# A change to a kernel

A Trainium2 kernel in raw Bass. Each change is traced through the code before it is run; then its result is given, and at the end why.

## The inputs

From the reference program:

~~~python
kernel_name = 'mk_hybrid_d1_jaxref_r8_fc5d6f'
~~~

The reference program's inputs, by name, type and shape:

~~~text
L0_attn_a_x: float32 [1, 2048, 128]
L0_attn_a_adaptive_scale: float32 [16]
L0_attn_a_Wq: float32 [1024, 128]
L0_attn_a_bq: float32 [1024]
L0_attn_a_Wk: float32 [1024, 128]
L0_attn_a_bk: float32 [1024]
L0_attn_a_Wv: float32 [1024, 128]
L0_attn_a_bv: float32 [1024]
L0_attn_a_Wo: float32 [128, 1024]
L0_attn_a_bo: float32 [128]
L0_attn_a_gamma: float32 [128]
L0_attn_a_beta: float32 [128]
L0_attn_b_w_aq: float32 [128, 8, 128]
L0_attn_b_w_ak: float32 [128, 8, 128]
L0_attn_b_w_av: float32 [128, 8, 128]
L0_attn_b_w_ao: float32 [8, 128, 128]
L0_ffn_W1: float32 [128, 512]
L0_ffn_b1: float32 [512]
L0_ffn_W2: float32 [512, 128]
L0_ffn_b2: float32 [128]
~~~

## The kernel

This version passes the check below. Parts that the changes do not touch are left out, as marked.

~~~python
from contextlib import ExitStack
import numpy as np
import concourse.bass as bass
from concourse import mybir
F32 = mybir.dt.float32
F32R = mybir.dt.float32r
F16 = mybir.dt.float16
I32 = mybir.dt.int32
ALU = mybir.AluOpType
ACT = mybir.ActivationFunctionType
X_AXIS = mybir.AxisListType.X
P = 128
T = 2048
D = 128
TILES = T // P
BLK = 512
BLOCKS = T // BLK
BT = BLK // P
EPS = 1e-5
HA, DA = 16, 64
SCALE_A = DA ** -0.5
ITER_A = HA // 2
UNITS_A = 2 * BLOCKS
STEPS_A = TILES // 2
G_A = UNITS_A * STEPS_A
# ... lines 26 to 33 stand in the diff
V1_AT = 2
V2_AT = V1_AT + DA
VCOL = V2_AT + DA
HB, DB = 8, 128
V1B_AT = 2
# ... lines 39 to 45 left out
SLOTS_B = 4
# ... lines 47 to 52 left out
ROW_UNIT = 2.0 ** 15
LIFT_B = float(np.log(2.0 ** 4))
OUT_A = 3 * HB
SCALES_B = 3 * HB + 1
def steps_b(qb):
    return BT * (qb + 1)
# ... lines 59 to 70 stand in the diff
        items += [("turned",)] if step == 3 else [("output",)] if step == 7 else []
    if not (last and hs == 1) and qb < 3 and step in HEAD_STEPS:
        part = HEAD_STEPS.index(step)
        items += [("project", 2 * qb + part)] if qb < 2 else [("values", part)]
    return items
# ... lines 76 to 83 left out
def plan_items_b():
    names = {"P": "project", "V": "values"}
    counts, items = {}, {}
    for qb, steps in enumerate(PLAN_B):
        for step, words in enumerate(steps):
# ... lines 89 to 105 left out
def ring_items_b(ul, step, first, last):
    hs, qb = divmod(ul, BLOCKS)
    items = []
    for item in ITEMS_OF_PLAN_B[qb, step]:
# ... lines 110 to 112 left out
        if item[0] in ("turned", "output") and first and ul == 0:
# ... lines 114 to 119 left out
    hs, qb = divmod(ul, BLOCKS)
    return (hs + (target < qb)) * BLOCKS + target
def count_items(items_of, units, steps_of, last=False):
    return sum(len(items_of(ul, s, False, last)) for ul in range(units) for s in range(steps_of(ul)))
# ... lines 124 to 126 left out
ROWS_LEAD = BLOCKS + 16
# ... lines 128 to 135 left out
def number_items_a():
    table, n = {}, LEAD_A
    for it in range(ITER_A):
        for ul in range(UNITS_A):
            for step in range(STEPS_A):
                items = ring_items_a(ul, step, it == 0, it == ITER_A - 1)
# ... lines 142 to 145 left out
ITEMS_A = number_items_a()
# ... lines 147 to 151 left out
PLACES_B = [(it, ul, step) for it in range(ITER_B) for ul in range(UNITS_B) for step in range(steps_b(ul % BLOCKS))]
def number_items_b():
    items_at, rows_of, values_of, n = {}, {0: ROWS_LEAD_B, 1: LEAD_B - 1}, {0: VALUES_AT[BLOCKS - 1]}, LEAD_B
    for g, (it, ul, step) in enumerate(PLACES_B):
        items_at[g] = []
        for item in ring_items_b(ul, step, it == 0, it == ITER_B - 1):
# ... lines 158 to 164 left out
ITEMS_B, ROWS_OF_B, VALUES_OF_B, END_B = number_items_b()
# ... lines 166 to 174 left out
    it, ul, step = PLACES_B[g - delay]
    return [(it * 2 + ul // BLOCKS, n, item[1]) for n, item in ITEMS_B[g - delay] if item[0] == "project"]
def build(nc, x, adaptive_scale, Wq, bq, Wk, bk, Wv, bv, Wo, bo, gamma, beta,
          w_aq, w_ak, w_av, w_ao, W1, b1, W2, b2, rope_cos, rope_sin, out):
    ctx = ExitStack()
    with ctx:
        def sb(name, shape, dt=F32):
            return ctx.enter_context(nc.sbuf_tensor(name, shape, dt))
        def pb(name, shape):
            return ctx.enter_context(nc.psum_tensor(name, shape, F32))
        def sem(name):
            return ctx.enter_context(nc.semaphore(name))
# ... lines 187 to 204 left out
        WOH = sb("WOH", [P, 8, D], F16)
        WOL = sb("WOL", [P, 8, D], F16)
# ... lines 207 to 210 left out
        HS = sb("HS", [P, BLOCKS, BLK], F16)
        LS = sb("LS", [P, BLOCKS, BLK], F16)
# ... lines 213 to 223 left out
        lifts = sb("lifts", [P, HA])
# ... lines 225 to 232 left out
        rowmask = sb("rowmask", [BT, BT, P])
# ... lines 234 to 253 left out
        vdown = sb("vdown", [P, 1])
        KH16, KL16, QH16, QL16 = ([sb(f"{name}16_{i}", [P, T], F16) for i in range(2)]
                                  for name in ("KH", "KL", "QH", "QL"))
        mask_ident = sb("mask_ident", [P, P], F16)
        later_keys = sb("later_keys", [P, P], F16)
# ... lines 259 to 264 stand in the diff
        braw = F[0:HA, 1, 0:P]
        sraw = F[:, 1, P:P + HA]
        WH, WL = (SHARED[:, i * HA * WCOL // 2:(i + 1) * HA * WCOL // 2].bitcast(F16).rearrange(
            "p (h c) -> p h c", c=WCOL) for i in range(2))
        QKB = SHARED[:, HA * WCOL:HA * WCOL + HA]
# ... lines 270 to 272 left out
        XH, XL = XNT[:, 0:T // 2].bitcast(F16), XNT[:, T // 2:T].bitcast(F16)
# ... lines 274 to 279 left out
        PA = PAB[:, 0:half_ab].bitcast(F16).rearrange("p (s q) -> p s q", s=SLOTS_A)
        PB = PAB[:, half_ab:2 * half_ab].bitcast(F16).rearrange("p (s q) -> p s q", s=SLOTS_A)
# ... lines 282 to 286 left out
        PAH = PBUF[:, 0:2 * BLK].bitcast(F16).rearrange("p (s q) -> p s q", s=SLOTS_B)
        PAL = PBUF[:, 2 * BLK:4 * BLK].bitcast(F16).rearrange("p (s q) -> p s q", s=SLOTS_B)
# ... lines 289 to 296 left out
        ST = [pb(f"ST{i}", [P, 2 * BLK]) for i in range(2)]
        RING = [pb(f"RING{i}", [P, BLK]) for i in range(2)]
        OO = pb("OO", [P, 2 * BLK])
        O = [OO[:, 0:BLK], OO[:, BLK:2 * BLK]]
        RING3 = [RING[0], RING[1], O[1]]
        QUARTER = [ST[i // 2][:, (i % 2) * BLK:(i % 2 + 1) * BLK] for i in range(4)]
        SB = [QUARTER[0], QUARTER[1]]
        OB = [(O[0], QUARTER[2]), (O[1], QUARTER[2])]
# ... lines 305 to 343 left out
        vscale_ready = sem("vscale_ready")
        wt_act = sem("wt_act")
        wt_dve = sem("wt_dve")
        ones_set = sem("ones_set")
# ... lines 348 to 353 stand in the diff
        wl_ready = sem("wl_ready")
        wv_high = sem("wv_high")
        wv_ready = sem("wv_ready")
        bv_ready = sem("bv_ready")
# ... lines 358 to 369 left out
        def phase(n):
            s = Phase()
            s.ring_put = sem(f"ring_put_{n}")
            s.ring_taken = sem(f"ring_taken_{n}")
# ... lines 374 to 377 left out
            s.scores = sem(f"scores_{n}")
            s.exps = sem(f"exps_{n}")
# ... lines 380 to 383 left out
        sa, sbb = phase("a"), phase("b")
        def wait(eng, s, value):
            if not isinstance(value, int) or value > 0:
                eng.wait_ge(s, value)
        def move_queries(eng, hs, blk):
            q = slice(blk * BLK, (blk + 1) * BLK)
            high, low = HS[:, blk, :], LS[:, blk, :]
            for dst, src in ((QL16[hs][0:DA, q], high[0:DA, :]), (QL16[hs][DA:P, q], low[0:DA, :]),
                             (QH16[hs][DA:P, q], high[0:DA, :])):
                eng.dma_start(dst, src).then_inc(parts_moved[blk], 16)
        def move_keys(eng, hs, blk, moved):
# ... lines 395 to 401 stand in the diff
        def _(sp):
            xin = x[0].rearrange("(t p) c -> p t c", p=P)
            for b in range(BLOCKS):
                sp.dma_start(X[:, b * BT:(b + 1) * BT, :], xin[:, b * BT:(b + 1) * BT, :]).then_inc(x_in[b], 16)
            sp.dma_start(wqk_raw[0:DA, :, :], Wq.rearrange("(h d) c -> d h c", d=DA)).then_inc(w_in, 16)
            sp.dma_start(wqk_raw[DA:P, :, :], Wk.rearrange("(h d) c -> d h c", d=DA)).then_inc(w_in, 16)
            sp.dma_start(braw[:, 0:DA], bq.rearrange("(h d) -> h d", d=DA)).then_inc(w_in, 16)
            sp.dma_start(braw[:, DA:P], bk.rearrange("(h d) -> h d", d=DA)).then_inc(w_in, 16)
            sp.dma_start(sraw, adaptive_scale.partition_broadcast(P)).then_inc(w_in, 16)
            sp.dma_start(wv_raw, Wv.rearrange("(j p) c -> p j c", p=P)).then_inc(vw_in, 16)
            sp.dma_start(wo_raw, Wo.rearrange("p (j c) -> p j c", c=P)).then_inc(vw_in, 16)
            sp.dma_start(bv_col[:, :], bv.rearrange("(j p) -> p j", p=P), allow_slow_non_contiguous=True
                         ).then_inc(vw_in, 16)
            for dst, src in ((bo_b, bo), (gamma_b, gamma), (beta_b, beta), (b2_b, b2)):
                sp.dma_start(dst[:, :], src.partition_broadcast(P)).then_inc(c_in, 16)
            sp.dma_start(b1c[:, :], b1.rearrange("(j p) -> p j", p=P), allow_slow_non_contiguous=True
                         ).then_inc(fw_in, 16)
            sp.dma_start(W1s[:, :], W1).then_inc(fw_in, 16)
            sp.dma_start(W2s[:, :, :], W2.rearrange("(j p) n -> p j n", p=P)).then_inc(fw_in, 16)
            wait(sp, wt_put, 8)
            sp.dma_start(WQKB[:, :, 0, :], w_aq).then_inc(bweights, 16)
            sp.dma_start(WQKB[:, :, 1, :], w_ak).then_inc(bweights, 16)
# ... lines 424 to 429 stand in the diff
            for blk in range(1, BLOCKS):
# ... lines 431 to 436 stand in the diff
                        wait(sp, sa.scores, head * BLOCKS * STEPS_A)
                        move_keys(sp, (head + 1) % 2, item[1], parts_moved)
                        move_queries(sp, (head + 1) % 2, item[1])
            wait(sp, sa.ring_taken, END_A)
            sp.dma_start(COS, rope_cos).then_inc(bweights, 16)
            sp.dma_start(SIN, rope_sin).then_inc(bweights, 16)
            sp.dma_start(WAO, w_ao.rearrange("h d m -> d h m")).then_inc(bweights, 16)
            oout = out[0].rearrange("(t p) c -> p t c", p=P)
            for b in range(BLOCKS):
                wait(sp, x_ready, BLOCKS + b + 1)
                sp.dma_start(oout[:, b * BT:(b + 1) * BT, :], X[:, b * BT:(b + 1) * BT, :]).then_inc(out_done, 16)
            wait(sp, out_done, 16 * BLOCKS)
        @block.gpsimd
        def _(pool):
            tick = [0]
            def link(ins):
                tick[0] += 1
                ins.then_inc(pchain, 1)
                pool.wait_ge(pchain, tick[0])
            link(pool.memset(ident[:, :], 0.0))
            pool.affine_select(out=ident[:, :], in_=ident[:, :], compare_op=ALU.not_equal, fill=1.0, base=0,
                               pattern=[[-1, P]], channel_multiplier=1).then_inc(consts, 1)
            link(pool.memset(mask_raw, 0.0))
            pool.affine_select(out=mask_raw[:, 0, :], in_=mask_raw[:, 0, :], compare_op=ALU.is_ge, fill=MASKED,
                               base=0, pattern=[[-1, P]], channel_multiplier=1)
            pool.affine_select(out=mask_raw[:, 1, :], in_=mask_raw[:, 1, :], compare_op=ALU.is_ge, fill=MASKED,
                               base=0, pattern=[[1, P]], channel_multiplier=-1).then_inc(consts, 1)
            link(pool.memset(rowmask[:, :, :], 0.0))
# ... lines 465 to 475 stand in the diff
                pool.wait_ge(wh_ready, i + 1)
                pool.tensor_tensor(WL[:, i * 4:i * 4 + 4, 0:P], w_scaled[:, i * 4:i * 4 + 4, :],
                                   WH[:, i * 4:i * 4 + 4, 0:P], ALU.subtract).then_inc(wl_ready, 1)
            pool.wait_ge(vw_in, 48)
            pool.wait_ge(vscale_ready, 2)
            pool.wait_ge(qk_summed, 2)
            pool.tensor_tensor(bv_wide, bv_col[:, :].unsqueeze(2).broadcast_to((P, 8, P)),
                               vup[:, 0:1].unsqueeze(2).broadcast_to((P, 8, P)), ALU.mult).then_inc(bv_ready, 1)
            def p_low(step, g):
                pool.wait_ge(sa.exps, g + 1)
                wait(pool, sa.pv, g - SLOTS_A + 1)
# ... lines 487 to 491 left out
            pool.tensor_tensor(XN[:, :, :], XN[:, :, :], bo_b[:, :].unsqueeze(1).broadcast_to((P, TILES, D)),
                               ALU.add).then_inc(xbo, 1)
            pool.tensor_tensor(X[:, :, :], X[:, :, :], beta_b[:, :].unsqueeze(1).broadcast_to((P, TILES, D)),
                               ALU.add).then_inc(xbo, 1)
# ... lines 496 to 498 left out
            def scale_weights_b(head):
# ... lines 500 to 503 left out
                at = 2 * HB + head
                pool.tensor_tensor(wb_tmp[:, head % 2, 2 * DB:3 * DB], WVB[:, head, :],
                                   b_up[:, at:at + 1].broadcast_to((P, DB)), ALU.mult).then_inc(wb_put, 1)
# ... lines 507 to 520 left out
            def add_b2(r, b):
                pool.wait_ge(xn_ready, (1 + 2 * r) * BLOCKS + b + 1)
                a = X[:, b * BT:(b + 1) * BT, :]
                pool.tensor_tensor(a, a, b2_b[:, :].unsqueeze(1).broadcast_to((P, BT, D)), ALU.add).then_inc(xb2, 1)
            half = DB // 2
            pool.wait_ge(wb_low, 1)
            for part, src in enumerate((WHB, WLB)):
                two = src[:, 0, 0:2 * DB].rearrange("p (a c) -> p a c", c=DB)
                pool.tensor_copy(swapped_b[:, part, :, 0:half], two[:, :, half:DB])
                pool.tensor_copy(swapped_b[:, part, :, half:DB], two[:, :, 0:half]).then_inc(swapped_ready, 1)
            for b in range(BLOCKS):
                add_b2(0, b)
            def rope_sum_b(j, item, f, swap):
                pool.wait_ge(sbb.ring_taken, item + 1)
                pool.tensor_tensor(f, f, swap, ALU.add).then_inc(sbb.rope_summed, 1)
            def low_b(hs, j, index, f):
                q = slice(j // 2 * BLK, (j // 2 + 1) * BLK)
                high, low = ((QH16, QL16), (KH16, KL16))[j % 2]
# ... lines 539 to 549 left out
            for g, (it, ul, step) in enumerate(PLACES_B):
                c0 = max(0, step - BT * (ul % BLOCKS)) * P
                pool.wait_ge(sbb.exps, g + 1)
                wait(pool, sbb.pv, g - SLOTS_B + 1)
# ... lines 554 to 567 left out
        def _(act):
# ... lines 569 to 723 left out
            for g, (it, ul, step) in enumerate(PLACES_B):
# ... lines 725 to 728 left out
                wait(act, p_low_ready_b, g - PR_SLOTS_B + 1)
                act.wait_ge(sbb.scores, g + 1)
                act.activation(PRB[g % PR_SLOTS_B][:, c0:BLK], SB[g % 2][:, c0:BLK], ACT.Exp, scale=scale)
                wait(act, sbb.pv, g - SLOTS_B + 1)
                act.activation(PAH[:, g % SLOTS_B, c0:BLK], SB[g % 2][:, c0:BLK], ACT.Exp, scale=scale
                               ).then_inc(sbb.exps, 1)
# ... lines 735 to 756 left out
        def _(dve):
            tick = [0]
            def link(ins):
                ins.then_inc(chain, 1)
                tick[0] += 1
                dve.wait_ge(chain, tick[0])
# ... lines 763 to 769 left out
            def normalise(n, b, src=X, signal=xn_ready):
                slot = n % SLOTS_LN
                dve.wait_ge(std_ready, n + 1)
                dve.reciprocal(rstd[:, slot, :], std[:, slot, :]).then_inc(rstd_ready, 1)
                dve.wait_ge(rstd_ready, n + 1)
                for i in range(BT):
                    ins = dve.tensor_scalar(XN[:, b * BT + i, :], src[:, b * BT + i, :], meanvar[:, slot, i, 0:1],
                                            rstd[:, slot, i:i + 1], ALU.subtract, ALU.mult)
# ... lines 778 to 783 stand in the diff
            ins.then_inc(zeros_set, 1)
            def scale_and_shift(n):
                slot = n % SLOTS_LN
                dve.wait_ge(std_ready, n + 1)
                dve.reciprocal(rstd[:, slot, :], std[:, slot, :]).then_inc(rstd_ready, 1)
                dve.wait_ge(rstd_ready, n + 1)
                dve.scalar_tensor_tensor(shift[:, slot, :], meanvar[:, slot, :, 0], -1.0, rstd[:, slot, :],
                                         ALU.mult, ALU.mult).then_inc(shift_ready, 1)
# ... lines 792 to 840 left out
            dve.tensor_reduce(vsum[:, :], PR[:, 0, :], X_AXIS, ALU.add).then_inc(vsum_ready, 1)
            def power_of_two():
# ... lines 843 to 846 left out
                dve.tensor_scalar(vup[:, :].bitcast(I32), vexp[:, :].bitcast(I32), -1.0, float(204 << 23),
                                  ALU.mult, ALU.add).then_inc(vscale_ready, 1)
                dve.tensor_scalar(vdown[:, :].bitcast(I32), vexp[:, :].bitcast(I32), 1.0, float(50 << 23),
                                  ALU.mult, ALU.add).then_inc(vscale_ready, 1)
            def low_block(count, b, bank):
                dve.wait_ge(xh_ready, count)
                q = slice(b * BLK, (b + 1) * BLK)
                dve.tensor_tensor(XL[:, q], bank[:, :], XH[:, q], ALU.subtract).then_inc(xnt_ready, 1)
            scale_heads()
            for i in range(4):
                dve.wait_ge(wt_put, i + 1)
                dve.tensor_tensor(w_scaled[:, i * 4:i * 4 + 4, :].rearrange("p h (a c) -> p h a c", c=DA),
                                  QUARTER[i].rearrange("p (h a c) -> p h a c", a=2, c=DA),
                                  qk_table[:, i * 4:i * 4 + 4, :].unsqueeze(3).broadcast_to((P, 4, 2, DA)),
                                  ALU.mult).then_inc(wt_dve, 1)
            power_of_two()
# ... lines 863 to 870 stand in the diff
                                         ALU.add, ALU.subtract).then_inc(sa.ring_taken, 1)
            def take_values_a(hs, half, bank, item):
                dve.wait_ge(sa.ring_put, item + 1)
                vp = VP[:, hs, half * 8:half * 8 + 8, :]
                vf = bank[:, :].rearrange("p (t c) -> p t c", c=DA)
                link(dve.tensor_copy(vp[:, :, V1_AT:V2_AT], vf))
                dve.tensor_tensor(vp[:, :, V2_AT:VCOL], vf, vp[:, :, V1_AT:V2_AT], ALU.subtract
                                  ).then_inc(sa.ring_taken, 1)
            def take_max(s, bank, item, qt, c, width, chunks, last, unit):
                dve.wait_ge(s.ring_put, item + 1)
                dve.reduce_max(maxes[:, qt, c:c + 1], bank[:, 0:width], X_AXIS).then_inc(s.ring_taken, 1)
                if last:
                    dve.wait_ge(s.ring_taken, item + 1)
                    dve.tensor_reduce(negmax[:, :], maxes[:, :, 0:chunks], X_AXIS, ALU.max, negate=True
                                      ).then_inc(s.max_ready, 1)
                    dve.wait_ge(s.max_ready, unit + 1)
            def take_max_a(bank, item, i, unit):
                dve.wait_ge(sa.ring_put, item + 1)
                dve.reduce_max(maxes[:, i // BLOCKS, i % BLOCKS:i % BLOCKS + 1], bank[:, :], X_AXIS
                               ).then_inc(sa.ring_taken, 1)
                if i == 15:
                    dve.wait_ge(sa.ring_taken, item + 1)
                    dve.tensor_reduce(negmax[:, :], maxes[:, :, :], X_AXIS, ALU.max, negate=True
                                      ).then_inc(sa.max_ready, 1)
                    dve.wait_ge(sa.max_ready, unit + 1)
            def take_rows(s, bank, item, dst, lift):
                dve.wait_ge(s.ring_put, item + 1)
# ... lines 898 to 903 stand in the diff
                dve.tensor_tensor(ATL[:, :], bank[:, :], ATH[:, :], ALU.subtract).then_inc(s.ring_taken, 1)
            def take_turned_b(bank, item, head):
                dve.wait_ge(sbb.ring_put, item + 1)
                at = 2 * HB + head
                dve.tensor_scalar(AT[:, :], bank[:, :], b_down[:, at:at + 1], None, ALU.mult
                                  ).then_inc(sbb.ring_taken, 1)
            def sum_squares_b(i):
                dve.wait_ge(b_squared, i + 1)
                src = PBUF[:, i * 8 * DB:(i + 1) * 8 * DB].rearrange("p (h c) -> p h c", c=DB)
                dve.tensor_reduce(b_sums[:, i * 8:(i + 1) * 8], src, X_AXIS, ALU.add).then_inc(b_summed, 1)
            def sum_squares_wo():
                dve.wait_ge(b_squared, 4)
                dve.tensor_reduce(b_sums[:, OUT_A:OUT_A + 1], wo_squares[:, :], X_AXIS, ALU.add).then_inc(b_summed, 1)
# ... lines 917 to 920 left out
            def bound_heads_b(bank, item):
                dve.wait_ge(sa.ring_put, item + 1)
                qk = 2 * HB
                dve.tensor_scalar(b_bound[:, 0:qk], bank[:, 0:qk], 4.0, 1e35, ALU.max, ALU.min)
                dve.tensor_scalar(b_bound[:, qk:SCALES_B], bank[:, qk:SCALES_B], 1e-30, 1e35, ALU.max, ALU.min
                                  ).then_inc(sa.ring_taken, 1)
                dve.wait_ge(sa.ring_taken, item + 1)
            def scale_heads_b(part):
# ... lines 929 to 941 left out
                else:
                    up = b_up[:, 0:2 * HB].rearrange("p (h a) -> p h a", a=2)
                    dve.scalar_tensor_tensor(lifts_b[:, :], up[:, :, 0], LIFT_B * DB, up[:, :, 1], ALU.mult,
                                             ALU.mult).then_inc(b_scaled, 1)
            def take_output_a(bank, item, qb):
                dve.wait_ge(sa.ring_put, item + 1)
                a = XN[:, qb * BT:(qb + 1) * BT, :].rearrange("p a c -> p (a c)")
                dve.scalar_tensor_tensor(a, bank[:, :], b_down[:, OUT_A:OUT_A + 1], a, ALU.mult, ALU.add
                                         ).then_inc(sa.ring_taken, 1)
            def take_output(s, bank, item, acc, qb):
                dve.wait_ge(s.ring_put, item + 1)
                a = acc[:, qb * BT:(qb + 1) * BT, :]
                dve.tensor_tensor(a, a, bank[:, :].rearrange("p (a c) -> p a c", c=D),
                                  ALU.add).then_inc(s.ring_taken, 1)
            def normalise_a(ul, units_done):
                hs, qb = divmod(ul, BLOCKS)
                dve.wait_ge(sa.pv, units_done * STEPS_A)
# ... lines 959 to 970 left out
            for i in range(2):
                dve.wait_ge(wv_high, i + 1)
                dve.scalar_tensor_tensor(WL[:, i * 8:(i + 1) * 8, WV_AT:WCOL],
                                         QUARTER[i].rearrange("p (a c) -> p a c", c=DA), vup[:, 0:1],
                                         WH[:, i * 8:(i + 1) * 8, WV_AT:WCOL], ALU.mult, ALU.subtract
                                         ).then_inc(wv_ready, 1)
            dve.wait_ge(consts, 4)
            for c in range(BLOCKS):
                for qt in range(BT):
                    n = BLOCKS + c * BT + qt
                    take_max_a(RING3[n % 3], n, qt * BLOCKS + c, 0)
                if c == 1:
# ... lines 983 to 989 stand in the diff
                for i in (2 * half, 2 * half + 1):
                    n = MAX_LEAD[i]
                    take_max_a(RING3[n % 3], n, i, 1)
            dve.wait_ge(xbo, 2)
            for g in range(ITER_A * G_A):
                u, step = divmod(g, STEPS_A)
                head, qb = divmod(u, BLOCKS)
                if step == LAG_A and u:
                    normalise_a((u - 1) % UNITS_A, u)
# ... lines 999 to 1008 left out
                for n, item in ITEMS_A[g]:
                    bank = RING3[n % 3]
                    if item[0] == "total":
                        bound_heads_b(bank, n)
# ... lines 1013 to 1021 stand in the diff
                        take_values_a((head + 1) % 2, item[1], bank, n)
                    elif item[0] == "turned":
                        take_turned(sa, bank, n)
                    else:
                        take_output_a(bank, n, (qb - 1) % BLOCKS)
            def settle(*places):
                for i in places:
# ... lines 1029 to 1033 left out
                    else:
                        dve.wait_ge(sa.ring_taken, END_A if b == 3 else END_A - 2)
# ... lines 1036 to 1061 left out
            def take_projected_b(j, bank, item, index):
                dve.wait_ge(sbb.ring_put, item + 1)
                wait(dve, sbb.operands_ready, index - 1)
                s, r = j % 2, bank
                q = slice(j // 2 * BLK, (j // 2 + 1) * BLK)
                half = DB // 2
                dve.tensor_tensor(F[:, s, :], r[:, :], COS[:, q], ALU.mult)
                dve.tensor_tensor(SWAP[0:half, s, :], r[half:P, :], SIN[0:half, q], ALU.mult)
                dve.tensor_tensor(SWAP[half:P, s, :], r[0:half, :], SIN[half:P, q], ALU.mult
                                  ).then_inc(sbb.ring_taken, 1)
# ... lines 1072 to 1082 left out
            def take_values_b(hs, part, bank, item, count):
                dve.wait_ge(vb_high, count)
                v = VBS[:, hs, part * BT:(part + 1) * BT, :]
                dve.tensor_tensor(v[:, :, V2B_AT:VB], bank[:, :].rearrange("p (t c) -> p t c", c=DB),
                                  v[:, :, V1B_AT:V2B_AT], ALU.subtract).then_inc(sbb.ring_taken, 1)
# ... lines 1088 to 1093 left out
            def take_block_b(b):
                for i in range(2):
                    j, item = 2 * b + i, PROJECT_AT[b] + 2 * i
                    q = slice(b * BLK, (b + 1) * BLK)
                    dve.wait_ge(sbb.ring_put, item + 1)
                    wait(dve, sbb.operands_ready, j - 3)
                    dve.tensor_tensor(F_LEAD[j % 4], RING3B[item % 3][:, :], COS[:, q], ALU.mult
                                      ).then_inc(sbb.ring_taken, 1)
# ... lines 1102 to 1138 left out
            for g, (it, ul, step) in enumerate(PLACES_B):
                hs, qb = divmod(ul, BLOCKS)
                head = it * 2 + hs
                place = g - (len(PLACES_B) - TILES)
# ... lines 1143 to 1172 left out
            dve.wait_ge(sbb.ring_taken, n)
# ... lines 1174 to 1178 left out
            dve.wait_ge(sbb.ring_taken, n + 2)
# ... lines 1180 to 1184 left out
        def _(pe):
# ... lines 1186 to 1192 left out
            for i in range(8):
# ... lines 1194 to 1210 left out
                at = (i if i < 4 else i % 2) * 4
# ... lines 1212 to 1214 left out
            def claim(s, item):
                wait(pe, s.ring_taken, item - 2)
            def claim_a(item):
                wait(pe, sa.ring_taken, item - RINGS_A + 1)
            def project_a(blk, item, head):
# ... lines 1220 to 1225 left out
                pe.matmul(bank[:, :], WH[:, head, 0:P], XL[:, q], start=False, stop=True).then_inc(sa.ring_put, 1)
            def values_a(half, item, head):
# ... lines 1228 to 1230 left out
                for t in range(8):
                    m = slice((half * 8 + t) * P, (half * 8 + t + 1) * P)
                    bank = RING3[item % 3][:, t * DA:(t + 1) * DA]
                    pe.matmul(bank, XH[:, m], wh, start=True, stop=False)
                    pe.matmul(bank, XH[:, m], wl, start=False, stop=False)
                    ins = pe.matmul(bank, XL[:, m], wh, start=False, stop=True)
                ins.then_inc(sa.ring_put, 1)
            def max_a(unit, i, item):
# ... lines 1239 to 1245 stand in the diff
                pe.matmul(RING3[item % 3][:, :], QL16[head % 2][:, at:at + P], KH16[head % 2][:, c * BLK:(c + 1) * BLK],
                          start=True, stop=True).then_inc(sa.ring_put, 1)
            def rows_a(item, unit):
                claim_a(item)
                pe.wait_ge(sa.max_ready, unit + 1)
                pe.transpose(RING3[item % 3][0:BT, 0:P], negmax[:, :], ident[:, :]).then_inc(sa.ring_put, 1)
            def total_b(item):
                claim_a(item)
                pe.wait_ge(b_summed, 4)
                pe.matmul(RING3[item % 3][:, 0:SCALES_B], ones_f[:, :], b_sums[:, :], start=True, stop=True
                          ).then_inc(sa.ring_put, 1)
            def rows(s, bank, item, unit):
                claim(s, item)
                pe.wait_ge(s.max_ready, unit + 1)
                pe.transpose(bank[0:BT, 0:P], negmax[:, :], ident[:, :]).then_inc(s.ring_put, 1)
            def turned(s, bank, item, src, units_done):
# ... lines 1262 to 1266 left out
                ins.then_inc(s.ring_put, 1)
            def output(s, bank, item, w, turned_item):
                claim(s, item)
                pe.wait_ge(s.ring_taken, turned_item + 1)
                for i in range(BT):
                    ins = pe.matmul(bank[:, i * D:(i + 1) * D], AT[:, i * P:(i + 1) * P], w, start=True, stop=True)
                ins.then_inc(s.ring_put, 1)
            pe.wait_ge(vscale_ready, 2)
            for blk in range(2):
                pe.wait_ge(xnt_ready, blk + 1)
                project_a(blk, blk, 0)
                pe.wait_ge(xn_ready, 2 + blk + 1)
                turn_block(2 + blk, 2 + blk, O[blk])
            pe.wait_ge(xnt_ready, BLOCKS)
            for blk in range(2, BLOCKS):
                project_a(blk, blk, 0)
# ... lines 1283 to 1289 stand in the diff
                    max_a(0, qt * BLOCKS + c, BLOCKS + c * BT + qt)
                if c == 1:
                    pe.wait_ge(wt_act, 2)
                    pe.wait_ge(bv_ready, 1)
                    for j in range(8):
# ... lines 1295 to 1297 left out
            rows_a(ROWS_LEAD, 0)
# ... lines 1299 to 1301 left out
            def pv_a(g, j):
# ... lines 1303 to 1307 left out
                if m == 0:
                    wait(pe, a2_ready, u)
                for qt in range(BT):
                    at = j * BLK + qt * P
                    high, low = PA[:, step % SLOTS_A, at:at + P], PB[:, step % SLOTS_A, at:at + P]
# ... lines 1313 to 1320 left out
            def output_a(item, turned_item, pair):
                claim_a(item)
                pe.wait_ge(sa.ring_taken, turned_item + 1)
                pe.wait_ge(wo_low, 1)
                high, low = WOH[:, pair, :], WOL[:, pair, :]
# ... lines 1326 to 1330 left out
                ins.then_inc(sa.ring_put, 1)
            def turned_a(item, qb, units_done):
# ... lines 1333 to 1336 left out
                ins.then_inc(sa.ring_put, 1)
            def scores_a(g):
                u, step = divmod(g, STEPS_A)
                head, qb = divmod(u, BLOCKS)
                hs = head % 2
                q = slice(qb * BLK, (qb + 1) * BLK)
                wait(pe, sa.exps, g - 1)
                for j in range(2):
                    keys = slice((2 * step + j) * P, (2 * step + j + 1) * P)
                    tile = ST[step % 2][:, j * BLK:(j + 1) * BLK]
# ... lines 1347 to 1352 stand in the diff
                head, qb = divmod(u, BLOCKS)
                if item[0] == "total":
                    total_b(n)
                elif item[0] == "max":
                    max_a(u + item[1], item[2], n)
                elif item[0] == "rows":
                    rows_a(n, u + 1)
                    rows_item = n
                elif item[0] == "project":
                    project_a(item[1], n, head + 1)
                elif item[0] == "values":
                    values_a(item[1], n, head + 1)
                elif item[0] == "turned":
                    turned_a(n, (qb - 1) % BLOCKS, u)
                    turned_item = n
                else:
                    output_a(n, turned_item, (u - 1) // UNITS_A)
            for g in range(ITER_A * G_A):
                u, step = divmod(g, STEPS_A)
# ... lines 1372 to 1378 stand in the diff
                    for half in range(2):
# ... lines 1380 to 1388 stand in the diff
                        pe.wait_ge(sa.ring_taken, last_values_item(head) + 1)
                    pv_a(g - LAG_A, 0)
                    for n, item in items[before:before + 1]:
                        ring_item_a(n, item, u)
                    pv_a(g - LAG_A, 1)
                    before += 1
                for n, item in items[before:]:
                    ring_item_a(n, item, u)
            for g in range(ITER_A * G_A - LAG_A, ITER_A * G_A):
# ... lines 1398 to 1401 left out
            pe.wait_ge(sa.ring_taken, END_A)
            def hidden_part(r, b, j):
                wait(pe, hid_ready, (r * BLOCKS + b - 1) * CH + j + 1)
# ... lines 1405 to 1410 left out
            def turn_x(n):
                pe.wait_ge(xn_ready, n + 1)
                wait(pe, xnt_ready, n)
                turn_block(n, n % BLOCKS, O[0])
            def ffn_out(r, b):
                wait(pe, x_ready, r * BLOCKS + b)
# ... lines 1417 to 1433 left out
            def project_b(j, bank, item, head):
# ... lines 1435 to 1440 left out
                pe.matmul(bank[:, :], WHB[:, head, w], XL[:, q], start=False, stop=True).then_inc(sbb.ring_put, 1)
            def values_b(part, bank, item, head):
# ... lines 1443 to 1451 left out
                ins.then_inc(sbb.ring_put, 1)
            def max_b(hs, qb, i, c, bank, item, head):
# ... lines 1454 to 1457 left out
                at = qb * BLK + i * P
                if c == qb:
                    pe.matmul(bank[:, i * P:(i + 1) * P], mask_ident[:, :], later_keys[:, :], start=True, stop=True)
                pe.matmul(bank[:, 0:width], QH16[hs][:, at:at + P], KH16[hs][:, c * BLK:c * BLK + width],
                          start=(c < qb), stop=True, skip_group_check=True).then_inc(sbb.ring_put, 1)
# ... lines 1463 to 1465 left out
            def project_lead(b):
                pe.wait_ge(xnt_ready, 2 * BLOCKS + b + 1)
                q = slice(b * BLK, (b + 1) * BLK)
                for i in range(2):
# ... lines 1470 to 1473 left out
                    high, low = swapped_b[:, 0, i, :], swapped_b[:, 1, i, :]
# ... lines 1475 to 1520 left out
            def pv_b(g, half):
# ... lines 1522 to 1529 left out
                for qt in range(max(2 * half, step - BT * qb), 2 * half + 2):
                    if step == 0 and qt == 3:
                        wait(pe, sbb.fourth_taken, it * UNITS_B + ul)
                    bank, at = (OB[ul % 2][0], qt * V2B_AT) if qt < 3 else (OB[ul % 2][1], 0)
                    o = bank[:, at:at + V2B_AT]
                    tile = slice(qt * P, (qt + 1) * P)
                    high, low = PAH[:, g % SLOTS_B, tile], PAL[:, g % SLOTS_B, tile]
# ... lines 1537 to 1573 left out
            for g, (it, ul, step) in enumerate(PLACES_B):
# ... lines 1575 to 1583 left out
                items = ITEMS_B[g]
# ... lines 1585 to 1618 left out
def rope_tables():
    half = DB // 2
# ... lines 1621 to 1642 left out
~~~

## The check

Each version is built for the chip and then run in the instruction-level simulator with its race detector on. The run must end, and the outputs must be finite and agree with the reference within bounds. A version can fail by a data race, a semaphore race, a deadlock, NaN or inf, wrong values, a read of memory that it has not written, or a refusal by the build. The simulator fills memory that was never written with NaN and refuses most reads of bytes that still belong to an earlier tile.

## Change 1, to the kernel above

~~~diff
--- before.py
+++ after.py
@@ -26,8 +26,9 @@
 SLOTS_A = 4
 LAG_A = 3
 PR_SLOTS = 3
-HEAD_STEPS = (0, 4)
-MOVES = 6
+HEAD_STEPS = (1, 5)
+QUERY_MOVES, KEY_MOVES = 3, 4
+MOVES = QUERY_MOVES + KEY_MOVES
 RINGS_A = 3
 WV_AT = 2 * DA
 WCOL = WV_AT + DA
@@ -59,12 +60,12 @@
 G_B = 2 * sum(steps_b(q) for q in range(BLOCKS))
 def ring_items_a(ul, step, first, last):
     hs, qb = divmod(ul, BLOCKS)
-    ahead, at = (1, 2 * step + 4) if step < 6 else (2, 2 * step - 12)
+    ahead, at = (1, 2 * step + 4) if step < 6 else (2, 0)
     items = []
     if first and (ul, step) == (3, 3):
         items += [("total",)]
-    if not (last and ul + ahead >= UNITS_A):
-        items += [("max", ahead, at), ("max", ahead, at + 1)]
+    if step % 2 == 0 and not (last and ul + ahead >= UNITS_A):
+        items += [("max", ahead, at + i) for i in range(4)]
     if step == 6 and not (last and ul + 1 == UNITS_A):
         items += [("rows", 1)]
     if ((ul - 1) % UNITS_A) // BLOCKS == 1 and not (first and ul == 0):
@@ -259,6 +260,7 @@
         later_keys_t = sb("later_keys_t", [P, P], F16)
         row_units = sb("row_units", [P, P], F16)
         MROW = sb("MROW", [P, 2, BLK], F16)
+        QX = sb("QX", [P, 2, BLK], F16)
         wqk_raw = RAW[:, 0:HA * P].rearrange("p (h c) -> p h c", c=P)
         wv_raw = RAW[:, HA * P:HA * P + HA * DA].rearrange("p (j c) -> p j c", c=P)
         wo_raw = RAW[:, HA * P + HA * DA:HA * P + 2 * HA * DA].rearrange("p (j c) -> p j c", c=P)
@@ -348,6 +350,7 @@
         zeros_set = sem("zeros_set")
         parts_moved = [sem(f"parts_moved{i}") for i in range(BLOCKS)]
         keys_lead = [sem(f"keys_lead{i}") for i in range(BLOCKS)]
+        qx_moved = sem("qx_moved")
         p_low_ready = sem("p_low_ready")
         xh_ready = sem("xh_ready")
         wh_ready = sem("wh_ready")
@@ -395,7 +398,8 @@
             q = slice(blk * BLK, (blk + 1) * BLK)
             high, low = HS[:, blk, :], LS[:, blk, :]
             for dst, src in ((KH16[hs][0:DA, q], high[DA:P, :]), (KH16[hs][DA:P, q], high[DA:P, :]),
-                             (KL16[hs][DA:P, q], low[DA:P, :])):
+                             (KL16[hs][DA:P, q], low[DA:P, :]),
+                             (KL16[hs][0:DA, q.start + P:q.start + 2 * P], low[DA:P, P:2 * P])):
                 eng.dma_start(dst, src).then_inc(moved[blk], 16)
         block = ctx.enter_context(nc.Block())
         @block.sync
@@ -424,6 +428,7 @@
             sp.dma_start(WVB, w_av).then_inc(bweights, 16)
             sp.wait_ge(sa.ring_taken, 1)
             move_queries(sp, 0, 0)
+            sp.dma_start(QX[0:DA, 0, :], LS[0:DA, 0, :]).then_inc(qx_moved, 16)
             for blk in range(2, BLOCKS):
                 sp.wait_ge(sa.ring_taken, blk + 1)
                 move_keys(sp, 0, blk, keys_lead)
@@ -431,6 +436,12 @@
                 move_queries(sp, 0, blk)
             for g in range(ITER_A * G_A):
                 head = g // STEPS_A // BLOCKS
+                if g % STEPS_A == 0 and g + STEPS_A < ITER_A * G_A:
+                    nhead, nqb = divmod(g // STEPS_A + 1, BLOCKS)
+                    wait(sp, sa.scores, g)
+                    sp.wait_ge(parts_moved[nqb], (nhead * MOVES + QUERY_MOVES) * 16)
+                    sp.dma_start(QX[0:DA, (nqb) % 2, :], QL16[nhead % 2][DA:P, nqb * BLK:(nqb + 1) * BLK]
+                                 ).then_inc(qx_moved, 16)
                 for n, item in ITEMS_A[g]:
                     if item[0] == "project":
                         sp.wait_ge(sa.ring_taken, n + 1)
@@ -465,11 +476,11 @@
             pool.affine_select(out=rowmask[:, :, :], in_=rowmask[:, :, :], compare_op=ALU.not_equal,
                                fill=1.0 / ROW_UNIT, base=0, pattern=[[-1, BT], [0, P]], channel_multiplier=1).then_inc(consts, 1)
             pool.memset(MROW[:, :, :], 0.0)
-            link(pool.memset(row_units[:, :], 0.0))
-            pool.memset(row_units[0:BT, :], ROW_UNIT)
             pool.wait_ge(zeros_set, 1)
             for i in range(2):
-                ins = pool.memset(KL16[i][0:BT, :], ROW_UNIT)
+                units = KL16[i][0:BT, :].rearrange("p (b t c) -> p b t c", t=BT, c=P)
+                pool.memset(units[:, :, 0, :], ROW_UNIT)
+                ins = pool.memset(units[:, :, 2:BT, :], ROW_UNIT)
             ins.then_inc(consts, 1)
             pool.memset(VP[:, :, :, 0:V1_AT], 1.0).then_inc(ones_set, 1)
             for i in range(4):
@@ -778,6 +789,10 @@
                 ins.then_inc(signal, 1)
             dve.memset(eps[:, :], EPS)
             dve.memset(ones_f[:, :], 1.0).then_inc(const_r, 1)
+            link(dve.memset(row_units[:, :], 0.0))
+            for at in (0, DA):
+                dve.memset(row_units[at:at + BT, :], ROW_UNIT)
+            dve.memset(QX[DA:P, :, :], 0.0)
             for i in range(2):
                 dve.memset(KL16[i][0:DA, :], 0.0)
                 ins = dve.memset(QH16[i][0:DA, :], 0.0)
@@ -863,8 +878,8 @@
             def take_projected_a(head, blk, bank, item):
                 dve.wait_ge(sa.ring_put, item + 1)
                 if head > 0:
-                    dve.wait_ge(keys_lead[blk], 3 * 16)
-                    dve.wait_ge(parts_moved[blk], (head * MOVES - 3) * 16)
+                    dve.wait_ge(keys_lead[blk], KEY_MOVES * 16)
+                    dve.wait_ge(parts_moved[blk], (head * MOVES - KEY_MOVES) * 16)
                 bias = QKB[:, head:head + 1]
                 link(dve.tensor_scalar(HS[:, blk, :], bank[:, :], bias, None, ALU.add))
                 dve.scalar_tensor_tensor(LS[:, blk, :], bank[:, :], bias, HS[:, blk, :],
@@ -898,6 +913,14 @@
                 rows = bank[0:BT, 0:P].unsqueeze(1).broadcast_to((BT, BT, P))
                 dve.scalar_tensor_tensor(dst.rearrange("p (a c) -> p a c", c=P), rows, lift, rowmask[:, :, :],
                                          ALU.add, ALU.mult).then_inc(s.ring_taken, 1)
+            def take_rows_a(bank, item, unit):
+                head, qb = divmod(unit, BLOCKS)
+                dve.wait_ge(sa.ring_put, item + 1)
+                rows = bank[0:BT, 0:P].unsqueeze(1).broadcast_to((BT, BT, P))
+                for dst in (QH16[head % 2][0:BT, qb * BLK:(qb + 1) * BLK], QX[DA:DA + BT, unit % 2, :]):
+                    ins = dve.scalar_tensor_tensor(dst.rearrange("p (a c) -> p a c", c=P), rows,
+                                                   lifts[0:BT, head:head + 1], rowmask[:, :, :], ALU.add, ALU.mult)
+                ins.then_inc(sa.ring_taken, 1)
             def take_turned(s, bank, item):
                 dve.wait_ge(s.ring_put, item + 1)
                 link(dve.tensor_copy(ATH[:, :], bank[:, :]))
@@ -983,7 +1006,7 @@
                     dve.wait_ge(c_in, 64)
                     dve.wait_ge(bo_put, 1)
                     dve.tensor_tensor(bo_b[:, :], bo_b[:, :], QUARTER[2][:, 0:D], ALU.add).then_inc(bo_ready, 1)
-            take_rows(sa, RING3[ROWS_LEAD % 3], ROWS_LEAD, QH16[0][0:BT, 0:BLK], lifts[0:BT, 0:1])
+            take_rows_a(RING3[ROWS_LEAD % 3], ROWS_LEAD, 0)
             for half in range(2):
                 n = VALUES_LEAD[half]
                 take_values_a(0, half, RING3[n % 3], n)
@@ -1013,9 +1036,7 @@
                     elif item[0] == "max":
                         take_max_a(bank, n, item[2], u + item[1])
                     elif item[0] == "rows":
-                        nhead, nqb = divmod(u + 1, BLOCKS)
-                        take_rows(sa, bank, n, QH16[nhead % 2][0:BT, nqb * BLK:(nqb + 1) * BLK],
-                                  lifts[0:BT, nhead:nhead + 1])
+                        take_rows_a(bank, n, u + 1)
                     elif item[0] == "project":
                         take_projected_a(head + 1, item[1], bank, n)
                     elif item[0] == "values":
@@ -1239,7 +1260,7 @@
                 head, qb = divmod(unit, BLOCKS)
                 if i == 0 and (head > 0 and qb == 0 or unit == 1):
                     for moved in parts_moved:
-                        pe.wait_ge(moved, (head * MOVES + 3) * 16)
+                        pe.wait_ge(moved, (head * MOVES + QUERY_MOVES) * 16)
                 claim_a(item)
                 qt, c = divmod(i, BLOCKS)
                 at = qb * BLK + qt * P
@@ -1283,7 +1304,7 @@
             pe.wait_ge(consts, 4)
             pe.wait_ge(zeros_set, 1)
             for c in range(BLOCKS):
-                pe.wait_ge(keys_lead[c], 3 * 16)
+                pe.wait_ge(keys_lead[c], KEY_MOVES * 16)
                 if c == 0:
                     pe.wait_ge(parts_moved[0], 3 * 16)
                 for qt in range(BT):
@@ -1347,6 +1368,47 @@
                     pe.matmul(tile, KH16[hs][:, keys], QL16[hs][:, q], start=True, stop=False)
                     ins = pe.matmul(tile, KL16[hs][:, keys], QH16[hs][:, q], start=False, stop=True)
                 ins.then_inc(sa.scores, 1)
+            def scores_in_halves_a(g, maxima):
+                u, step = divmod(g, STEPS_A)
+                head, qb = divmod(u, BLOCKS)
+                hs = head % 2
+                q = slice(qb * BLK, (qb + 1) * BLK)
+                lower, upper = slice(0, DA), slice(DA, P)
+                keys0, keys1 = (slice((2 * step + j) * P, (2 * step + j + 1) * P) for j in range(2))
+                tile0, tile1 = (ST[step % 2][:, j * BLK:(j + 1) * BLK] for j in range(2))
+                kh0, kl0, kh1, kl1 = (KH16[hs][upper, keys0], KL16[hs][upper, keys0],
+                                      KH16[hs][lower, keys1], KL16[hs][lower, keys1])
+                qh0, ql0, rows0 = QH16[hs][upper, q], QL16[hs][upper, q], QX[upper, u % 2, :]
+                qh1, ql1, rows1 = QL16[hs][lower, q], QX[lower, u % 2, :], QH16[hs][lower, q]
+                def maximum(place, queries, half):
+                    if not maxima:
+                        return
+                    item, (_, ahead, i) = maxima[place]
+                    mhead, mqb = divmod(u + ahead, BLOCKS)
+                    if i == 0 and mqb == 0:
+                        for moved in parts_moved:
+                            pe.wait_ge(moved, (mhead * MOVES + QUERY_MOVES) * 16)
+                    qt, c = divmod(i, BLOCKS)
+                    at = mqb * BLK + qt * P
+                    claim_a(item)
+                    pe.matmul(RING3[item % 3][:, :], queries[mhead % 2][half, at:at + P],
+                              KH16[mhead % 2][half, c * BLK:(c + 1) * BLK], start=True, stop=True
+                              ).then_inc(sa.ring_put, 1)
+                if step == 0:
+                    pe.wait_ge(qx_moved, (u + 1) * 16)
+                maximum(0, QL16, lower)
+                maximum(1, QH16, upper)
+                wait(pe, sa.exps, g - 1)
+                pe.matmul(tile0, kh0, qh0, start=True, stop=False)
+                pe.matmul(tile1, kh1, qh1, start=True, stop=False)
+                pe.matmul(tile0, kl0, qh0, start=False, stop=False)
+                pe.matmul(tile1, kl1, qh1, start=False, stop=False)
+                pe.matmul(tile0, kh0, ql0, start=False, stop=False)
+                maximum(2, QL16, lower)
+                pe.matmul(tile0, row_units[upper, :], rows0, start=False, stop=True)
+                pe.matmul(tile1, row_units[lower, :], rows1, start=False, stop=False)
+                pe.matmul(tile1, kh1, ql1, start=False, stop=True).then_inc(sa.scores, 1)
+                maximum(3, QH16, upper)
             rows_item, turned_item = ROWS_LEAD, None
             def ring_item_a(n, item, u):
                 nonlocal rows_item, turned_item
@@ -1372,7 +1434,12 @@
                 head, qb = divmod(u, BLOCKS)
                 if step == 0:
                     pe.wait_ge(sa.ring_taken, rows_item + 1)
-                if g != 1:
+                items = ITEMS_A[g]
+                beside = []
+                if step % 2 == 0:
+                    beside = [] if g == 0 else [(n, item) for n, item in items if item[0] == "max"]
+                    scores_in_halves_a(g, beside)
+                elif g != 1:
                     scores_a(g)
                 if g == 0:
                     scores_a(1)
@@ -1380,9 +1447,8 @@
                         values_a(half, VALUES_LEAD[half], 0)
                         for i in (2 * half, 2 * half + 1):
                             max_a(1, i, MAX_LEAD[i])
-                items = ITEMS_A[g]
                 before = sum(item[0] == "max" for n, item in items)
-                for n, item in items[:before]:
+                for n, item in items[len(beside):before]:
                     ring_item_a(n, item, u)
                 if g >= LAG_A:
                     if step == LAG_A and qb == 0:
~~~

### Trace

**1. The hunks in order.**
- Constants: `HEAD_STEPS` becomes (1, 5); `MOVES` = 3 + 4 = 7.
- `ring_items_a`: four "max" items on even steps, none on odd steps.
- `QX`: [P, 2, 512] F16, 2 KiB per partition. New semaphore `qx_moved`.
- `move_keys`: a fourth DMA into `KL16[hs][0:DA]`, tile 1 of each block.
- sync: one lead DMA into `QX[0:DA, 0]`, then one per unit in the g loop.
- gpsimd: unit rows leave tile 1; the `row_units` memsets move to DVE, with a `QX[DA:P]` memset.
- `take_projected_a`: counts in `KEY_MOVES`/`MOVES`. `take_rows_a` writes `QH16` and `QX`.
- PE: `QUERY_MOVES`/`KEY_MOVES` counts, `scores_in_halves_a` on even steps, and reslicing of the max items.

**2. Max schedule.** Step 0 covers unit u+1, i = 4..7; step 2 has 8..11; step 4 has 12..15; step 6 has unit u+2, i = 0..3. That is sixteen per unit, and `rows` for u+1 follows at step 6. Unit 1's first four come from `MAX_LEAD`. At g = 0 `beside` is empty, so `items[0:before]` still issues all four. At g = 2 `beside` has four and `items[4:4]` is empty. Nothing is lost or doubled.

**3. Is the split product complete?** Even steps are 0, 2, 4, 6, so keys0 is tile 0, 4, 8, 12 and keys1 is tile 1, 5, 9, 13. keys1 is always t = 1 in its block, exactly `q.start + P:q.start + 2 * P`. tile0 gets kh·qh, kl·qh, kh·ql and rows, all on partitions 64..127. tile1 gets kh·qh, kl·qh, rows and kh·`QX` low, all on 0..63. Odd steps use t = 2, 3, where `units[:, :, 2:BT, :]` keeps the unit rows. The algebra holds.

**4. PSUM and row tiles.** The upper half writes tile0 and the lower half tile1, which are two 2 KiB banks of `ST[0]`. Maxima 0, 1, 2 go to three different `RING3` banks. Maximum 3 reuses bank 0's slot from the other row half, but `claim_a(item)` waits for `ring_taken >= item - 2`, so maximum 0 has been read and is complete. tile0 and tile1 each start once and stop once. No bank is shared by two row tiles in flight.

**5. Can the claims deadlock?** Maximum 0 of step g needs item n-3, a DVE take from step g-1 or earlier. Maximum 3 needs maximum 0, which DVE takes on `ring_put`. The printed DVE wait on `sa.pv` is at step 3, an odd step. Lines 999 to 1008 are left out; the printed lines show no cycle.

**6. `KL16` tile 1 against the zero memset.** DVE zeros `KL16[i][0:DA]` early. The moves read HS and LS, which DVE writes later in its strict FIFO, after chained waits. The pool's unit-row memsets write only t = 0, 2, 3. For head+1 the moves wait on `sa.scores >= head * 32`, so head-1's readers are finished. The writes are separated.

**7. `parts_moved` counts.** Head 0 gives 3 increments of 16, since its keys go to `keys_lead` (4). Head 1 adds 7, making 10 = 1·7 + 3. `take_projected_a` for head 1 waits for 7 - 4 = 3, and for head 2 for 14 - 4 = 10. At qb = 2 of head h, sync waits for (7h+3)·16 on block 3 after issuing h+1's moves. That level had already been reached before DVE took the newer projection, so it is not ambiguous.

**8. New DVE operands.** `row_units[64:68]` starts at 64, which is legal. `QX[DA:DA + BT]` is the output, while the SBUF inputs `lifts` and `rowmask` start at 0 together. PE waits on `zeros_set`, incremented by a later DVE memset, before reading `row_units` or `QX` zeros. `consts` still reaches 4, as the removed pool lines had no increment.

**9. `QX` data reuse.** Iteration u fills slot (u+1)%2 after `sa.scores >= 8u`, so unit u-1's readers are done. The lead DMA reads LS block 0; DVE rewrites that at g = 1, after PE has passed `qx_moved >= 16` and put the projection. If that wait means what it says, the reuse is sound.

**10. Does the `qx_moved` wait mean what it says?** Call the lead DMA #1; iteration u issues #(u+2). PE at unit u runs `pe.wait_ge(qx_moved, (u + 1) * 16)`, intending #1 to #(u+1).

First trip: sync issues #1, then moves blocks 2 and 3, waiting on `sa.ring_taken`. At g = 0, `wait(sp, sa.scores, g)` has value 0, so nothing is emitted. The next wait is `parts_moved[1] >= 48`, about other DMAs. Then #2 is issued with `.then_inc(qx_moved, 16)`. No line makes sync wait on `qx_moved`. PE's wait for 16 can therefore be met by, say, 12 increments of #1 and 4 of #2.

**11. Does a later trip close it?** At u = 5, sync waits for `sa.scores >= 40`, then issues #7. PE needs 96, meaning #1 to #6, before it increments scores to 41. Scores of 40 only imply that PE passed unit 4's wait for 80, hence #5. #6 may still be in flight beside #7. The last units have the same offset of one, except unit 63, after which nothing more is issued.

The Trainium skill's DMA page says that completion is not FIFO per issuing engine and warns that two in-flight DMAs sharing one semaphore can satisfy a threshold before the earlier one has landed. Sync's program order therefore does not close this. The fault remains: one semaphore serves both slots.

**12. Consequence.** PE could read `QX[lower, u % 2]` before it has landed, a data race following from the ambiguous wait. The ambiguous increment is the primary fault and appears at unit 0, on the first wait.

**13. Weighing.** Schedule, arithmetic, banks, `parts_moved` counts and operand starts hold. The unresolved point is `qx_moved`, where #(u+2) is issued without order against PE's wait for #(u+1). The forecast is a semaphore race reported at the first `qx_moved` wait. A pass remains possible if the check orders DMAs of one queue.

Verdict before the run: it fails with a semaphore race (chance of passing: 17 in 100).

### Result

The version failed with a semaphore race.

~~~text
SemaphoreRace: SP (I-119) increments semaphore 153:qx_moved from 32 to 48 and is not ordered after PE (I-14158)'s wait for it >= 32, which can be met by SP (I-100) (incremented it to 32) and also by this update: on hardware the wait may pass after either.
~~~

## Trying a fix

Step 10 found this fault. `I-14158` is PE's `qx_moved` wait at unit 1, not the first wait that step 12 forecast; `I-100` fills unit 1's slot, and `I-119`, unit 2's fill (32 to 48), needs only scores of 8. Each `QX` slot needs its own semaphore.

~~~diff
--- before.py
+++ after.py
@@ -351,5 +351,5 @@
         parts_moved = [sem(f"parts_moved{i}") for i in range(BLOCKS)]
         keys_lead = [sem(f"keys_lead{i}") for i in range(BLOCKS)]
-        qx_moved = sem("qx_moved")
+        qx_moved = [sem(f"qx_moved{i}") for i in range(2)]
         p_low_ready = sem("p_low_ready")
         xh_ready = sem("xh_ready")
@@ -429,5 +429,5 @@
             sp.wait_ge(sa.ring_taken, 1)
             move_queries(sp, 0, 0)
-            sp.dma_start(QX[0:DA, 0, :], LS[0:DA, 0, :]).then_inc(qx_moved, 16)
+            sp.dma_start(QX[0:DA, 0, :], LS[0:DA, 0, :]).then_inc(qx_moved[0], 16)
             for blk in range(2, BLOCKS):
                 sp.wait_ge(sa.ring_taken, blk + 1)
@@ -442,5 +442,5 @@
                     sp.wait_ge(parts_moved[nqb], (nhead * MOVES + QUERY_MOVES) * 16)
                     sp.dma_start(QX[0:DA, (nqb) % 2, :], QL16[nhead % 2][DA:P, nqb * BLK:(nqb + 1) * BLK]
-                                 ).then_inc(qx_moved, 16)
+                                 ).then_inc(qx_moved[nqb % 2], 16)
                 for n, item in ITEMS_A[g]:
                     if item[0] == "project":
@@ -1396,5 +1396,5 @@
                               ).then_inc(sa.ring_put, 1)
                 if step == 0:
-                    pe.wait_ge(qx_moved, (u + 1) * 16)
+                    pe.wait_ge(qx_moved[u % 2], (u // 2 + 1) * 16)
                 maximum(0, QL16, lower)
                 maximum(1, QH16, upper)
~~~

The fill for unit u+2 goes out after `sa.scores >= 8 * (u + 1)`, so after PE passed unit u's wait on the same semaphore. Unit u is fill number u // 2 + 1 of its slot; `BLOCKS` is even, so `nqb % 2` names that slot. Unit 63 waits for 512, which 32 fills supply. One semaphore more is needed. A later fault in the half-row scores or the left-out lines could still show, but the printed orderings hold. Chance of passing: 82 in 100.

The patched version passed the check.

The pass confirms that with `qx_moved[0]` and `qx_moved[1]` no race is reported and the outputs agree; it was not run on a chip. The patch cures the fault: each slot's next fill goes out after PE has passed that slot's previous wait. It adds no ordering and keeps the prefetch a unit ahead, at the price of one more semaphore. The try said that `I-119` "needs only scores of 8"; it also waits for `parts_moved[2] >= 48`, but the copies that raise that count were issued before `I-100`, so they do not order `I-100`'s increments before it.

## Why change 1 failed

An increment that a wait did not count is safe if it is ordered after the wait, or after the increments that the wait counted; here it is neither. The rule rests on the Trainium skill's DMA page: early engine completions of a later DMA can fill the count of an earlier one. Before the change there was no `QX` and no such wait; `scores_a` read `QL16` directly.

On a chip the matmuls could read part of `QX[lower, u % 2, :]` before it lands. The skill page supports that harm, although a whole unit normally separates the copies; not run.

The trace in hindsight. The real cause was reached. Steps 10 and 11 decided it. Step 11 holds; step 10's example at the first wait is another matter, as follows.

Step 12 "appears at unit 0, on the first wait" and step 13 "reported at the first `qx_moved` wait" are false as to the report: it names unit 1's wait, the second. The first wait is not in the same position. Before #2, sync waits for `parts_moved[1] >= 48`, which is raised by copies issued after #1, and a DMA's increment lands only after the earlier writes of its engine. That may put #1's increments before #2, so step 10's "12 increments of #1 and 4 of #2" is not borne out by the run.

Step 8 "the removed pool lines had no increment" is false: the removed `link(...)` incremented `pchain` once; none touched `consts`.

Step 5 stopped at left-out lines. The patched version's pass, with only `qx_moved` and its uses changed, settles the doubts on maxima, banks and `parts_moved` for the simulator only.

To carry over. When a change adds a prefetch DMA per unit on one shared semaphore, check that the next copy's increment is ordered after the consumer's wait for the previous copy, or after the increments which that wait counts. A semaphore for each slot gives the first order where the refill already waits for the slot's old readers; on a shared one, that same wait falls short by one unit.
